# A change to a kernel

A Trainium2 kernel in raw Bass. Each change is traced through the code before it is run; then its result is given, and at the end why.

## The kernel

This version passes the check below. Parts that the changes do not touch are left out, as marked.

~~~python
import math
from contextlib import ExitStack
import numpy as np
import concourse.bass as bass
from concourse import mybir
F32 = mybir.dt.float32
F16 = mybir.dt.float16
BF16 = mybir.dt.bfloat16
I32 = mybir.dt.int32
U32 = mybir.dt.uint32
ALU = mybir.AluOpType
ACT = mybir.ActivationFunctionType
AX = mybir.AxisListType
def adaln_block(nc, x, wq, wk, wv, wo, wr, br, w1, b1, w2, b2, c, wmod, rope_cos, rope_sin, out):
    NB, T, M = x.shape
    H, D = wq.shape[1], wq.shape[2]
    P = 128
    TT = T // P
# ... lines 19 to 21 left out
    WS = 64.0
# ... lines 23 to 25 left out
    K = 2
    F = w1.shape[2]
    FC = F // P
    NTOK = NB * T
    NTT = NB * TT
    TILE = 2 * P
    NTILES = (K * NTOK + E * (TILE - 1)) // TILE
    ENTRIES = NTILES + 1
# ... lines 34 to 39 stand in the diff
        phase = [ctx]
        def sb(name, shape, dt=F32):
            return phase[0].enter_context(nc.sbuf_tensor(name, shape, dt))
        def ps(name, shape, dt=F32):
            return phase[0].enter_context(nc.psum_tensor(name, shape, dt))
        def sem(name):
            return ctx.enter_context(nc.semaphore(name))
        x_all = sb("x_all", [P, NB * TT, M])
        weights = sb("weights", [P, NTT, K])
        token_at = sb("token_at", [P, NTT, K])
# ... lines 50 to 58 left out
        y_rows = nc.dram_tensor("y_rows", [K * NTOK, M], F32).ap()
        mod_dram = nc.dram_tensor("mod_dram", [NB, 2 * M], F32).ap()
        phase[0] = attention = ExitStack()
# ... lines 62 to 69 left out
        mod_t = sb("mod_t", [P, 4, NB])
        mod_rows = sb("mod_rows", [NB, 2 * M])
# ... lines 72 to 74 left out
        guard_a, guard_b = start[0:NB, 0:2 * M], start[0:NB, 2 * M:4 * M]
        c_sb, silu_c, silu_ct = start[0:NB, 4 * M:5 * M], start[0:NB, 5 * M:6 * M], start[:, 6 * M:6 * M + NB]
        b_rows = start[0:E * FC + E, 6 * M + NB:7 * M + NB]
# ... lines 78 to 108 left out
        rows = [sb(f"rows{k}", [P, K, TT, RW]) for k in range(2)]
# ... lines 110 to 121 left out
        top_f = sb("top_f", [P, TT, K])
# ... lines 123 to 127 left out
        one_hot = sb("one_hot", [P, TT * K, E])
# ... lines 129 to 133 left out
        place_k = sb("place_k", [P, TT * K, E])
        place_f = sb("place_f", [P, TT * K])
        place = [sb(f"place{k}", [P, TT * K], I32) for k in range(2)]
# ... lines 137 to 148 left out
        names = """w_in c_in wv_in const_in x_in0 x_in1 ga_in0 ga_in1 consts_ready ones_ready silu_done ct_done
# ... lines 150 to 156 left out
            place_f_done place_ready table_step tail_filled0 tail_filled1 gates_in b_turned b_ready w_ex_in0 w_ex_in1
            ex_hi_done ex_split b_in tile_in0 tile_in1 tile_in2 tile_in3 tile_in4 tile_in5 tile_in6 tile_in7
            places_ready t_done x_hi_done x_split up_done gelu_done hid_hi_done hid_split down_done y_cols_done back_done y_step
            y_stored0 y_stored1 y_stored2 y_stored3 y_stored4 y_stored5 y_stored6 y_stored7 back_in0
            back_in1 back_in2 back_in3 first_done mix_done gated sum_done out_stored0 out_stored1
            out_stored2 out_stored3""".split()
        S = {n: sem(n) for n in names}
        def wait(e, name, value):
            if isinstance(value, int) and value <= 0:
                return
            e.wait_ge(S[name], value)
        counted = {}
        def alone(e, name, value):
            if isinstance(value, int):
                wait(e, name, value)
            else:
                if e not in counted:
                    counted[e] = e.alloc_register("awaited")
                e.reg_mov(counted[e], value)
                e.wait_ge(S["consts_ready"], 1)
                e.wait_ge(S[name], counted[e])
        def iterations(e, body):
            def live(n):
                return [0 <= n + d < NB for d in (2, 1, 0, -1, -2, -3, -4, -5, -6)]
            for n in range(-2, 8):
                body(n // 2, n % 2, live(n))
            with e.Fori(4, NB // 2 - 1) as half:
                for parity in range(2):
                    body(half, parity, [True] * 9)
            for n in range(NB - 2, NB + 6):
                body(n // 2, n % 2, live(n))
# ... lines 188 to 200 left out
        def cap(v, most):
            return min(v, most) if isinstance(v, int) else v
        block = attention.enter_context(nc.Block())
        def fill_tails(e, k):
            e.wait_ge(S["table_step"], 1)
            e.wait_ge(S["filled"], 16 * SPARE)
            for expert in range(k, E, 2):
                end = e.value_load(counts_i[0:1, expert:expert + 1], min_val=0, max_val=NTOK)
                e.dma_start(x_rows[bass.ds(end + expert * REGION, TILE), :].rearrange("(p s) c -> p s c", p=P),
                            filler[:, :, :]).then_inc(S[f"tail_filled{k}"], 16)
            e.wait_ge(S[f"tail_filled{k}"], 16 * E // 2)
        @block.sync
        def _(sp):
            sp.dma_start(c_sb, c).then_inc(S["c_in"], 16)
            sp.dma_start(wmod_sb, wmod).then_inc(S["c_in"], 16)
            sp.dma_start(x_all[:, 0:TT, :], x[0].rearrange("(t p) m -> p t m", p=P)).then_inc(S["x_in0"], 16)
            sp.dma_start(x_all[:, TT:2 * TT, :], x[1].rearrange("(t p) m -> p t m", p=P)).then_inc(S["x_in1"], 16)
# ... lines 218 to 230 left out
            for k in range(2):
                mine = slice(k * E // 2, (k + 1) * E // 2)
# ... lines 233 to 242 left out
            sp.dma_start(mod_dram, mod_rows[:, :]).then_inc(S["mod_stored"], 16)
            sp.wait_ge(S["mod_stored"], 16)
            for parity in range(2):
                sp.dma_start(ga_b[parity][:, :], mod_dram[parity:parity + 1, 0:M].broadcast_to([P, M]))\
                    .then_inc(S[f"ga_in{parity}"], 16)
            xv = x.rearrange("b (t p) m -> p (b t) m", p=P)
            with sp.Fori(1, NB // 2) as half:
                for parity in range(2):
                    sp.wait_ge(S[f"x_in{parity}"], 16 * half)
                    sp.dma_start(x_all[:, bass.ds(half * (2 * TT) + parity * TT, TT), :],
                                 xv[:, bass.ds(half * (2 * TT) + parity * TT, TT), :])\
                        .then_inc(S[f"x_in{parity}"], 16)
            with sp.Fori(1, NB // 2) as half:
                for parity in range(2):
                    row = bass.ds(half * 2 + parity, 1)
                    alone(sp, "x2_done", 4 * half + 2 * parity - 2)
                    sp.wait_ge(S[f"ga_in{parity}"], 16 * half)
                    sp.dma_start(ga_b[parity][:, :], mod_dram[row, 0:M].broadcast_to([P, M]))\
                        .then_inc(S[f"ga_in{parity}"], 16)
            fill_tails(sp, 0)
        @block.gpsimd
        def _(pool):
            pool.memset(ident[:, :], 0.0).then_inc(S["consts_ready"], 1)
            pool.memset(ident_bf[:, :], 0.0).then_inc(S["consts_ready"], 1)
            pool.memset(causal_bf[:, :], 0.0).then_inc(S["consts_ready"], 1)
            pool.wait_ge(S["consts_ready"], 3)
            for tile in (ident, ident_bf):
                pool.affine_select(out=tile[:, :], in_=tile[:, :], compare_op=ALU.not_equal, fill=1.0,
                                   base=0, pattern=[[-1, P]], channel_multiplier=1).then_inc(S["consts_ready"], 1)
            pool.affine_select(out=causal_bf[:, :], in_=causal_bf[:, :], compare_op=ALU.is_ge, fill=MASKED,
# ... lines 273 to 279 stand in the diff
            pool.wait_ge(S["iota_done"], 2)
            pool.affine_select(out=before_bf[:, :], in_=before_bf[:, :], compare_op=ALU.is_ge, fill=1.0,
                               base=0, pattern=[[-1, P]], channel_multiplier=1).then_inc(S["iota_done"], 1)
            pool.memset(filler[:, :, M:RW], SKIP).then_inc(S["iota_done"], 1)
            pool.iota(base_e[:, :], pattern=[[REGION, E]], base=0, channel_multiplier=0,
                      allow_small_or_imprecise_dtypes=True).then_inc(S["iota_done"], 1)
            pool.memset(ones_e[:, :], 1.0).then_inc(S["iota_done"], 1)
            pool.iota(iota_t[:, :], pattern=[[1, ENTRIES]], base=0, channel_multiplier=0,
# ... lines 288 to 302 left out
            def body(half, parity, live):
                n = 2 * half + parity
                _, X, A, B, C, R, N2, RT, ST = live
                other = 1 - parity
                def roots():
                    ssq_in, r = ssq[other], rr[other]
                    wait(pool, "guess_done", 2 * (n + 1))
                    wait(pool, "sq_done", cap(NU * H * n, NU * H * NB))
                    pool.tensor_tensor(out=vx[:, 0:NU * H], in0=ssq_in[:, :], in1=rms_eps[:, :], op=ALU.add)\
                        .then_inc(S["chain_done"], 1)
                    wait(pool, "mv_done", cap(TT * (n + 2), TT * NB))
                    pool.tensor_tensor(out=vx[:, NU * H:NU * H + TT],
                                       in0=mv[other][:, :, 1:2].rearrange("p t o -> p (t o)"), in1=ln_eps[:, :],
                                       op=ALU.add).then_inc(S["chain_done"], 1)
                    wait(pool, "mv2_done", TT * (n - 3))
                    pool.tensor_tensor(out=vx[:, NU * H + TT:NCH],
                                       in0=mv2[parity][:, :, 1:2].rearrange("p t o -> p (t o)"), in1=ln_eps[:, :],
                                       op=ALU.add).then_inc(S["chain_done"], 1)
                    wait(pool, "chain_done", SUMS * (n + 2))
                    pool.tensor_tensor(out=half_vx[:, :], in0=vx[:, :], in1=minus_half[:, :], op=ALU.mult)\
                        .then_inc(S["newton_step"], 1)
                def newton():
                    r = rr[other]
                    wait(pool, "guess_done", 2 * (n + 2))
                    pool.tensor_tensor(out=correction[:, :], in0=guess[:, :], in1=guess[:, :], op=ALU.mult)\
                        .then_inc(S["newton_step"], 1)
                    wait(pool, "newton_step", 4 * (n + 1) + 2)
                    pool.tensor_tensor(out=correction[:, :], in0=correction[:, :], in1=half_vx[:, :], op=ALU.mult)\
                        .then_inc(S["newton_step"], 1)
                    wait(pool, "newton_step", 4 * (n + 1) + 3)
                    pool.tensor_tensor(out=correction[:, :], in0=correction[:, :], in1=three_halves[:, :], op=ALU.add)\
                        .then_inc(S["newton_step"], 1)
                    wait(pool, "newton_step", 4 * (n + 2))
                    wait(pool, "exp_done", cap(2 * H * (n - 2), 2 * H * NB))
                    wait(pool, "xn_ready", cap(TT * n, TT * NB))
                    wait(pool, "xn2_done", TT * (n - 5))
                    pool.tensor_tensor(out=r[:, :], in0=correction[:, :], in1=guess[:, :], op=ALU.mult)\
                        .then_inc(S["rr_done"], 1)
                def add(h):
                    u, heads = h // 2, slice(h % 2 * HH * D, (h % 2 + 1) * HH * D)
                    wait(pool, "rope_done", 2 * NU * n + h + 1)
                    pool.tensor_tensor(out=roped[parity][:, u, heads], in0=roped[parity][:, u, heads],
                                       in1=rope_b[:, u % 2, heads], op=ALU.add).then_inc(S["add_done"], 1)
                def scale_queries(t):
# ... lines 347 to 349 left out
                    r = rr[other][:, t * H:(t + 1) * H].rearrange("p (h o) -> p h o", o=1).to_broadcast([P, H, D])
                    pool.tensor_tensor(out=v, in0=v, in1=r, op=ALU.mult).then_inc(S["qs_done"], 1)
                def gated_residual():
# ... lines 353 to 356 left out
                    pool.tensor_tensor(out=a[:, :, :], in0=a[:, :, :],
                                       in1=ga_b[other][:, :].rearrange("p (o m) -> p o m", o=1)
                                           .to_broadcast([P, TT, M]), op=ALU.mult).then_inc(S["x2_done"], 1)
                    xs = x_all[:, bass.ds(TT * b, TT), :]
                    wait(pool, "x2_done", 2 * b + 1)
                    pool.tensor_tensor(out=xs, in0=xs, in1=a[:, :, :], op=ALU.add).then_inc(S["x2_done"], 1)
                def scatter(t):
                    b = n - 6
                    alone(pool, "place_ready", b + 1)
                    alone(pool, "rows_tagged", b + 1)
                    for j in range(K):
                        at = place[parity][:, t * K + j:t * K + j + 1]
                        pool.indirect_dma_start(
                            out=x_rows, out_offset=bass.IndirectOffsetOnAxis(ap=at, axis=0),
                            in_=rows[parity][:, j, t, :], in_offset=None).then_inc(S[f"scattered{parity}"], 16)
                if A:
                    add(0)
# ... lines 374 to 377 left out
                if A:
                    add(1)
# ... lines 380 to 383 left out
                if ST:
                    b = n - 6
                    wait(pool, "place_e_done", b + 1)
                    pe3 = place_e[:, :, :].rearrange("p t (o e) -> p t o e", o=1).to_broadcast([P, TT, K, E])
                    pool.tensor_tensor(out=place_k[:, :, :].rearrange("p (t j) e -> p t j e", j=K),
                                       in0=one_hot[:, :, :].rearrange("p (t j) e -> p t j e", j=K), in1=pe3,
                                       op=ALU.mult).then_inc(S["place_k_done"], 1)
                if A:
                    add(2)
                if B:
                    scale_queries(1)
                if A:
                    add(3)
                if RT:
                    b = n - 5
                    wait(pool, "route_step", STEPS * b + E_REC)
                    pool.tensor_tensor(out=score[:, :, :], in0=e_lg[:, :, :],
                                       in1=e_rec[:, :].rearrange("p (t o) -> p t o", o=1).to_broadcast([P, TT, E]),
                                       op=ALU.mult).then_inc(S["scored"], 1)
                if ST:
# ... lines 404 to 406 left out
                    w = weights[:, bass.ds(TT * b, TT), :]
                    pool.tensor_tensor(out=w[:, :, 1:2], in0=w[:, :, 0:1],
                                       in1=e_gap[:, :].rearrange("p (t o) -> p t o", o=1), op=ALU.mult)\
                        .then_inc(S["second_weight"], 1)
                if A:
                    add(4)
                if ST:
                    scatter(1)
                if A:
                    add(5)
# ... lines 417 to 428 left out
                if A:
                    add(6)
                if RT:
                    b = n - 5
                    oh = one_hot[:, :, :].rearrange("p (t j) e -> p t j e", j=K)
                    wait(pool, "route_step", STEPS * b + ONE_HOT)
                    wait(pool, "px_done", b)
                    pool.tensor_tensor(out=chosen[:, :, :], in0=oh[:, :, 0, :], in1=oh[:, :, 1, :], op=ALU.add)\
                        .then_inc(S["chose"], 1)
                    wait(pool, "chose", b + 1)
                    pool.tensor_tensor(out=counts[parity][:, :], in0=counts[other][:, :], in1=chosen[:, 0, :],
                                       op=ALU.add).then_inc(S["counted_a"], 1)
                    wait(pool, "counted_a", b + 1)
                    pool.tensor_tensor(out=counts[parity][:, :], in0=counts[parity][:, :], in1=chosen[:, 1, :],
                                       op=ALU.add).then_inc(S["counted"], 1)
                if A:
                    add(7)
                if RT:
                    b = n - 5
                    alone(pool, "rows_copied", b + 1)
                    pool.tensor_copy(rows[other][:, :, :, M:RW].rearrange("p j t o -> p j (t o)"),
                                     token_at[:, bass.ds(TT * b, TT), :].rearrange("p t j -> p j t"))\
                        .then_inc(S["rows_tagged"], 1)
            iterations(pool, body)
            for k in range(2):
                pool.wait_ge(S[f"scattered{k}"], 16 * TT * K * NB // 2)
        @block.scalar
        def _(act):
# ... lines 457 to 459 left out
            for k in range(2):
                nc.scalar.activation(wqk_hi[:, k * HD:(k + 1) * HD], roped[0][:, k, :], ACT.Copy, scale=WS)\
                    .then_inc(S["hi_done"], 1)
            act.wait_ge(S["wvt_done"], 1)
            nc.scalar.activation(roped[1][:, 0, :], UN[0][:, :], ACT.Copy).then_inc(S["wvt_ready"], 1)
            act.wait_ge(S["wvo_done"], 1)
            nc.scalar.activation(roped[1][:, 1, :], UN[1][:, :], ACT.Copy, scale=WS).then_inc(S["wvo_scaled"], 1)
            act.wait_ge(S["wvo_scaled"], 1)
            nc.scalar.activation(wvo_hi[:, :], roped[1][:, 1, :], ACT.Copy).then_inc(S["wvo_hi_done"], 1)
# ... lines 469 to 471 left out
            def body(half, parity, live):
                n = 2 * half + parity
                _, X, A, B, C, R, N2, RT, ST = live
                for h in range(H):
                    if C:
# ... lines 477 to 485 left out
                        nc.scalar.activation(probs[:, h % NPR, 0:T], SC[h % 2][:, 0:T], ACT.Exp,
                                             scale=r[:, kc:kc + 1]).then_inc(S["exp_done"], 1)
                        nc.scalar.activation(probs[:, h % NPR, T:T + P], SC[h % 2][:, T:T + P], ACT.Exp,
                                             scale=r[:, kc + H:kc + H + 1]).then_inc(S["exp_done"], 1)
                    if isinstance(n, int) and n in (0, 1):
                        staged, hi, _ = expert_weights(n, h)
                        wait(act, f"w_ex_in{n}", 32)
                        nc.scalar.activation(hi, staged, ACT.Copy, scale=WS).then_inc(S["ex_hi_done"], 1)
                    if X and h == H_AT:
# ... lines 495 to 497 left out
                        nc.scalar.activation(h_t[:, :], UN[1][:, 0:T], ACT.Identity,
                                             scale=mod_t[:, 1, bass.ds(b, 1)],
                                             bias=mod_t[:, 0, bass.ds(b, 1)]).then_inc(S["ht32_done"], 1)
                    if RT and h == H_AT:
                        b = n - 5
                        wait(act, "h2_back", b + 1)
                        if not isinstance(b, int) or b >= 2:
                            act.wait_ge(S[f"scattered{1 - parity}"], 16 * TT * K * (half + (parity - 7) // 2 + 1))
                        turned = UN[1][:, 4 * P:4 * P + T].rearrange("p (j t m) -> p j t m", j=1, t=TT)
                        nc.scalar.activation(rows[1 - parity][:, :, :, 0:M], turned.to_broadcast([P, K, TT, M]),
                                             ACT.Copy).then_inc(S["rows_copied"], 1)
# ... lines 509 to 544 left out
                    if B and h in VALUES:
# ... lines 546 to 548 left out
                        nc.scalar.activation(vals[1 - parity][:, t, :, 0:D],
                                             UN[1][:, :].rearrange("p (h c) -> p h c", h=H), ACT.Copy,
                                             scale=1.0 / WS).then_inc(S["vals_ready"], 1)
# ... lines 552 to 561 left out
                    if N2 and h == H2_AT:
# ... lines 563 to 566 left out
                        nc.scalar.activation(h2_t[:, :], UN[1][:, 0:T], ACT.Identity,
                                             scale=mod_t[:, 3, bass.ds(b, 1)],
                                             bias=mod_t[:, 2, bass.ds(b, 1)]).then_inc(S["h2t_copied"], 1)
# ... lines 570 to 572 left out
        def _(dve):
            dve.wait_ge(S["ct_done"], 1)
            nc.vector.tensor_copy(silu_ct, OP[0][:, 0:NB]).then_inc(S["ct_ready"], 1)
# ... lines 576 to 580 left out
            nc.vector.tensor_copy(mod_rows[:, :], SC[1][0:NB, 0:2 * M]).then_inc(S["mod_copied"], 1)
            dve.wait_ge(S["mod_copied"], 3)
            nc.vector.tensor_scalar(guard_a, mod_rows[:, :], 0.0, 2.0, ALU.is_ge, ALU.mult).then_inc(S["guard_done"], 1)
            nc.vector.scalar_tensor_tensor(out=guard_b, in0=mod_rows[:, :], scalar=-1.0, in1=mod_rows[:, :],
                                           op0=ALU.mult, op1=ALU.max).then_inc(S["guard_done"], 1)
# ... lines 586 to 588 left out
            nc.vector.scalar_tensor_tensor(out=mod_rows[:, :], in0=guard_b, scalar=0.25, in1=guard_a,
                                           op0=ALU.max, op1=ALU.mult).then_inc(S["guard_done"], 1)
# ... lines 591 to 603 left out
            def body(half, parity, live):
                n = 2 * half + parity
                L, X, A, _, C, R, N2, RT, ST = live
# ... lines 607 to 629 left out
                def route(b, step):
                    at = STEPS * b
                    def after(k):
                        own = alone if step in (TOP_S0, TOP_S1, TOP_I0, TOP_I1) else wait
# ... lines 634 to 672 left out
                def first_weight_den():
                    wait(dve, "gap_exp", n - 5)
                    nc.vector.tensor_scalar(w_den[:, :], e_gap[:, :], 1.0, None, ALU.add).then_inc(S["w_den_done"], 1)
# ... lines 676 to 723 left out
                for h in range(H):
# ... lines 725 to 736 left out
                    if A:
                        wait(dve, "sq_done", HH * (w + 1))
                        wait(dve, "tr_done", NU * (n - 1))
                        nc.vector.tensor_tensor(
# ... lines 741 to 743 left out
                            op=ALU.mult).then_inc(S["ropea_done"], 1)
# ... lines 745 to 751 left out
                    if A:
                        wait(dve, "add_done", w - 3)
                        nc.vector.tensor_tensor(
# ... lines 755 to 758 left out
                            op=ALU.mult).then_inc(S["rope_done"], 1)
# ... lines 760 to 819 left out
            link(nc.vector.tensor_reduce(out=tile_r[:, :], in_=behind, op=ALU.add, axis=AX.X))
            link(nc.vector.tensor_tensor(out=tile_r[:, :], in0=iota_t[:, :], in1=tile_r[:, :], op=ALU.subtract))
            link(nc.vector.tensor_scalar(tile_r[:, :], tile_r[:, :], float(TILE), None, ALU.mult))
            link(nc.vector.scalar_tensor_tensor(out=table[:, 1, :], in0=tile_e[:, :], scalar=float(REGION),
                                                in1=tile_r[:, :], op0=ALU.mult, op1=ALU.add))
            link(nc.vector.tensor_scalar(table[:, 0, :], tile_e[:, :], float(E - 1), None, ALU.min))
            link(nc.vector.tensor_scalar(table[:, 2, :], tile_e[:, :], float(E - 1), float(F), ALU.min, ALU.mult))
        @block.tensor
        def _(pe):
            pe.wait_ge(S["silu_done"], 1)
            pe.wait_ge(S["consts_ready"], 6)
            nc.tensor.transpose(OP[0][:, 0:NB], silu_c, ident[0:NB, 0:NB]).then_inc(S["ct_done"], 1)
            pe.wait_ge(S["ct_ready"], 1)
            for k, j in enumerate((0, 1, 3, 4)):
                nc.tensor.matmul(SC[0][:, k * NB:(k + 1) * NB], wmod_sb[:, j * M:(j + 1) * M], silu_ct,
                                 start=True, stop=True)
            for k, j in enumerate((2, 5)):
                ins = nc.tensor.matmul(SC[1][0:NB, k * M:(k + 1) * M], silu_ct, wmod_sb[:, j * M:(j + 1) * M],
# ... lines 838 to 860 left out
            def body(half, parity, live):
                n = 2 * half + parity
                _, X, A, B, C, _, N2, RT, ST = live
# ... lines 864 to 876 left out
                for h in range(H):
# ... lines 878 to 880 left out
                    if C:
# ... lines 882 to 885 left out
                        mask = causal_bf[:, :].rearrange("p (o c) -> p o c", o=1).to_broadcast([P, TT, P])
# ... lines 887 to 891 left out
                    if A:
# ... lines 893 to 896 left out
                        if isinstance(n, int) and n == 0 and h == 0:
                            wait(pe, "split_done", 2)
                        wait(pe, "rope_done", w - 1)
                        toks = slice(t * P, (t + 1) * P)
# ... lines 901 to 904 left out
                    if (h == 0 and B) or (h == H_AT and X and not B) or (h == H2_AT and N2 and not B):
                        wait(pe, "h2t_copied", cap(n - 4, NB))
                        wait(pe, "ht32_done", cap(n + 1, NB))
# ... lines 908 to 928 left out
                    if B and h in VALUES:
                        b, t = n - 1, VALUES[h]
                        if isinstance(n, int) and n == 1:
# ... lines 932 to 936 left out
                        toks = slice(t * P, (t + 1) * P)
# ... lines 938 to 947 left out
                    if RT and h == H_AT:
# ... lines 949 to 951 left out
                        else:
                            wait(pe, "tr_copied", NU * NB)
# ... lines 954 to 967 left out
                    if RT and h == 1:
                        b = n - 5
                        wait(pe, "h2t_copied", b + 1)
                        wait(pe, "acc_done", cap(TT * (g - 2), TT * H * NB))
# ... lines 972 to 978 left out
                    if ST and h == 2:
                        b = n - 6
                        wait(pe, "counted", b + 1)
                        wait(pe, "acc_done", cap(TT * (g - 2), TT * H * NB))
                        wait(pe, "place_e_done", b)
                        dst = OP[1][:, BESIDE:BESIDE + TT * E]
                        both = counts[parity][:, :].rearrange("p (o e) -> p o e", o=1).to_broadcast([P, TT, E])
# ... lines 986 to 1000 left out
            iterations(pe, body)
            wait(pe, "counted", NB)
            wait(pe, "rows_copied", NB)
            wait(pe, "h2t_copied", NB)
            nc.tensor.matmul(UN[1][:, 0:E], ones_bf[:, :], counts[0][:, :], start=True, stop=True)\
                .then_inc(S["count_done"], 1)
        attention.close()
        phase[0] = late = ExitStack()
# ... lines 1009 to 1014 stand in the diff
        x_lo = [sb(f"x_lo{k}", [P, TILE], F16) for k in range(2)]
        hidden = [sb(f"hidden{k}", [P, FC, TILE]) for k in range(2)]
        hid_hi = [sb(f"hid_hi{k}", [P, FC, TILE], F16) for k in range(2)]
        hid_lo = [sb(f"hid_lo{k}", [P, FC, TILE], F16) for k in range(2)]
# ... lines 1019 to 1029 stand in the diff
            for n in range(1 - SLOTS, NTILES + 2):
                body(n // SLOTS, n % SLOTS, live(n))
        def round_of(turn, slot, d):
            return turn + (slot + d) // SLOTS, (slot + d) % SLOTS
        def entries(e, column):
            registers = [e.alloc_register(f"entry{k}") for k in range(SLOTS)]
            most = (E - 1, E * REGION + (SPARE - 1) * TILE, (E - 1) * F)[column]
            def value(slot):
                return e.snap(registers[slot % SLOTS], min_val=0, max_val=most)
            def fetch(slot, i):
                if not isinstance(i, int) or 0 <= i < NTILES:
                    e.reg_load(registers[slot % SLOTS], table[0:1, column, bass.ds(i, 1)])
            return value, fetch
        block = experts.enter_context(nc.Block())
        @block.sync
        def _(sp):
            first_row, fetch = entries(sp, 1)
            fetch(0, 0)
            def body(turn, slot, live):
                LOAD, _, _, _, _ = live
                if LOAD:
                    i = SLOTS * turn + slot + SLOTS - 1
                    before, at = round_of(turn, slot, SLOTS - 1)
                    alone(sp, "places_ready", i - SLOTS + 1)
# ... lines 1054 to 1062 stand in the diff
                _, _, _, _, BACK = live
                if BACK:
                    i = SLOTS * turn + slot - 2
                    at = (slot - 2) % SLOTS
                    alone(pool, "y_step", 2 * (i + 1))
                    for s in range(TS):
                        pool.indirect_dma_start(
                            out=y_rows, out_offset=bass.IndirectOffsetOnAxis(ap=place_y[at][:, s:s + 1], axis=0),
# ... lines 1071 to 1078 stand in the diff
            fetch(0, 0)
            def body(turn, slot, live):
                n = SLOTS * turn + slot
                _, T1, UPW, _, BACK = live
                parity, other = slot % 2, 1 - slot % 2
                if T1:
                    i = n + 1
                    wait(act, "t_done", i + 1)
                    wait(act, "up_done", FC * (i - 1))
                    nc.scalar.activation(x_hi[other][:, :], XT[0][:, 0:TILE], ACT.Copy).then_inc(S["x_hi_done"], 1)
                if BACK:
                    i = n - 2
                    wait(act, "down_done", i + 1)
                    wait(act, "back_done", i - 1)
                    nc.scalar.activation(y_cols[parity][:, :], DN[parity][:, 0:TILE], ACT.Identity, scale=1.0 / WS,
                                         bias=b_t[:, bass.ds(expert(slot - 2) + E * FC, 1)])\
                        .then_inc(S["y_cols_done"], 1)
                if UPW:
                    mine = expert(slot)
                    def gelu(k):
                        wait(act, "up_done", FC * n + k + 1)
                        wait(act, "hid_split", 2 * (n - 1))
                        nc.scalar.activation(hidden[parity][:, k, :], UP[k // 2][:, (k % 2) * 512:(k % 2) * 512 + TILE],
                                             ACT.Gelu, bias=b_t[:, bass.ds(mine * FC + k, 1)], scale=1.0 / WS)\
                            .then_inc(S["gelu_done"], 1)
                    def high(k):
                        pair = slice(k * FC // 2, (k + 1) * FC // 2)
                        wait(act, "gelu_done", FC * n + (k + 1) * FC // 2)
                        wait(act, "down_done", n - 1)
                        nc.scalar.activation(hid_hi[parity][:, pair, :], hidden[parity][:, pair, :], ACT.Copy)\
                            .then_inc(S["hid_hi_done"], 1)
                    for k in range(FC):
                        gelu(k)
                        if k == FC // 2:
                            high(0)
# ... lines 1114 to 1119 stand in the diff
                n = SLOTS * turn + slot
                _, T1, UPW, _, BACK = live
                parity, other = slot % 2, 1 - slot % 2
                if T1:
                    i = n + 1
                    wait(dve, "x_hi_done", i + 1)
                    wait(dve, "up_done", FC * (i - 1))
                    nc.vector.tensor_tensor(out=x_lo[other][:, :], in0=XT[0][:, 0:TILE], in1=x_hi[other][:, :],
                                            op=ALU.subtract).then_inc(S["x_split"], 1)
                    before, at = round_of(turn, slot, 1)
                    wait(dve, f"y_stored{at}", 16 * TS * before)
                    nc.vector.tensor_copy(place_y[at][:, :], tile_x[at][:, :, M:RW]
                                          .rearrange("p s o -> p (s o)")).then_inc(S["places_ready"], 1)
                if BACK:
                    i = n - 2
                    at = (slot - 2) % SLOTS
                    wait(dve, "back_done", i + 1)
                    nc.vector.tensor_scalar(y_pos[:, :, :].rearrange("p s m -> p (s m)"), YR[:, 0:TILE], 0.0, None,
                                            ALU.max).then_inc(S["y_step"], 1)
                    wait(dve, "y_step", 2 * i + 1)
                    nc.vector.scalar_tensor_tensor(out=y_out[at][:, :, :].rearrange("p s m -> p (s m)"),
                                                   in0=YR[:, 0:TILE], scalar=0.0,
                                                   in1=y_pos[:, :, :].rearrange("p s m -> p (s m)"),
                                                   op0=ALU.min, op1=ALU.add).then_inc(S["y_step"], 1)
                if UPW:
                    for k in range(2):
                        pair = slice(k * FC // 2, (k + 1) * FC // 2)
                        wait(dve, "hid_hi_done", 2 * n + k + 1)
                        wait(dve, "down_done", n - 1)
                        nc.vector.tensor_tensor(out=hid_lo[parity][:, pair, :], in0=hidden[parity][:, pair, :],
# ... lines 1150 to 1155 stand in the diff
            fetch(0, 0)
            def body(turn, slot, live):
                n = SLOTS * turn + slot
                _, T1, UPW, DOWN, BACK = live
                parity, other = slot % 2, 1 - slot % 2
                if T1:
                    i = n + 1
                    before, at = round_of(turn, slot, 1)
                    wait(pe, f"tile_in{at}", 16 * (before + 1))
                    wait(pe, "x_split", i)
                    for s in range(TS):
                        ins = nc.tensor.transpose(XT[0][:, s * P:(s + 1) * P], tile_x[at][:, s, 0:M], ident[:, :])
                    ins.then_inc(S["t_done"], 1)
                if UPW:
                    mine = columns_of(slot)
                    wait(pe, "x_split", n + 1)
                    for k in range(FC):
                        wait(pe, "gelu_done", FC * (n - 1) + k + 1)
                        dst = UP[k // 2][:, (k % 2) * 512:(k % 2) * 512 + TILE]
                        cols = bass.ds(mine + k * P, P)
                        nc.tensor.matmul(dst, w1_hi[:, cols], x_hi[parity][:, :], start=True, stop=False)
                        nc.tensor.matmul(dst, w1_hi[:, cols], x_lo[parity][:, :], start=False, stop=False)
                        nc.tensor.matmul(dst, w1_lo[:, cols], x_hi[parity][:, :], start=False, stop=True)\
                            .then_inc(S["up_done"], 1)
                    fetch(slot + 1, n + 1)
                if BACK:
                    i = n - 2
                    wait(pe, "y_cols_done", i + 1)
                    wait(pe, "y_step", 2 * i)
                    for s in range(TS):
                        ins = nc.tensor.transpose(YR[:, s * M:(s + 1) * M], y_cols[parity][:, s * P:(s + 1) * P],
                                                  ident[:, :])
                    ins.then_inc(S["back_done"], 1)
                if DOWN:
                    i = n - 1
                    mine = columns_of(slot - 1)
                    wait(pe, "y_cols_done", i - 1)
                    wait(pe, "hid_split", 2 * (i + 1))
                    dst = DN[other][:, 0:TILE]
                    for k in range(FC):
                        cols = bass.ds(mine + k * M, M)
                        nc.tensor.matmul(dst, w2_hi[:, cols], hid_hi[other][:, k, :], start=(k == 0), stop=False)
                        nc.tensor.matmul(dst, w2_hi[:, cols], hid_lo[other][:, k, :], start=False, stop=False)
                        ins = nc.tensor.matmul(dst, w2_lo[:, cols], hid_hi[other][:, k, :], start=False,
                                               stop=(k == FC - 1))
# ... lines 1201 to 1291 stand in the diff
def rope_tables(length, width, base=1250.0):
    half = width // 2
    pos = np.arange(length, dtype=np.float32)[:, None]
    freqs = np.power(np.float32(base), -np.arange(half, dtype=np.float32) / np.float32(half)).astype(np.float32)
    rad = (pos * freqs[None, :]).astype(np.float32)
    cos, sin = np.cos(rad).astype(np.float32), np.sin(rad).astype(np.float32)
    return cos, np.concatenate([-sin, sin], axis=1)
# ... lines 1299 to 1312 left out
~~~

## The check

Each version is built for the chip and then run in the instruction-level simulator with its race detector on. The run must end, and the outputs must be finite and agree with the reference within bounds. A version can fail by a data race, a semaphore race, a deadlock, NaN or inf, wrong values, a read of memory that it has not written, or a refusal by the build. The simulator fills memory that was never written with NaN and refuses most reads of bytes that still belong to an earlier tile.

## Change 1, to the kernel above

~~~diff
--- before.py
+++ after.py
@@ -34,6 +34,9 @@
     SPARE = NTILES - K * NTOK // TILE
     REGION = NTOK + TILE
     RW = M + 1
+    GROUP = 2
+    GT = GROUP * TT
+    GROUPS = NB // GROUP
     SKIP = float(1 << 20)
     ctx = ExitStack()
     with ctx:
@@ -273,7 +276,8 @@
                                base=0, pattern=[[1, P]], channel_multiplier=-1).then_inc(S["consts_ready"], 1)
             pool.memset(before_bf[:, :], 0.0).then_inc(S["iota_done"], 1)
             pool.memset(filler[:, :, :], 0.0).then_inc(S["iota_done"], 1)
-            pool.iota(token_at[:, :, :], pattern=[[P, NTT], [NTOK, K]], base=0, channel_multiplier=1,
+            pool.iota(token_at[:, :, :].rearrange("p (n g) j -> p n g j", g=GT),
+                      pattern=[[P * GT * K, GROUPS], [K, GT], [1, K]], base=0, channel_multiplier=GT * K,
                       allow_small_or_imprecise_dtypes=True).then_inc(S["iota_done"], 1)
             pool.iota(iota_e[:, :], pattern=[[1, E]], base=0, channel_multiplier=0,
                       allow_small_or_imprecise_dtypes=True).then_inc(S["iota_done"], 1)
@@ -1009,6 +1013,7 @@
         gb_all = sb("gb_all", [P, NB, M])
         phase[0] = experts = ExitStack()
         SLOTS = 8
+        GATE_STEPS = 8
         tile_x = [sb(f"tile_x{k}", [P, TILE // P, RW]) for k in range(SLOTS)]
         place_y = [sb(f"place_y{k}", [P, TILE // P], I32) for k in range(SLOTS)]
         x_hi = [sb(f"x_hi{k}", [P, TILE], F16) for k in range(2)]
@@ -1019,11 +1024,19 @@
         y_cols = [sb(f"y_cols{k}", [P, TILE]) for k in range(2)]
         y_pos = sb("y_pos", [P, TILE // P, M])
         y_out = [sb(f"y_out{k}", [P, TILE // P, M]) for k in range(SLOTS)]
+        CS = 4
+        back = [sb(f"back{k}", [P, GT, K, M]) for k in range(CS)]
+        gated = [sb(f"gated{k}", [P, GT, M]) for k in range(2)]
+        sums = [sb(f"sums{k}", [P, GT, M]) for k in range(CS)]
         XT = [ps(f"xt{k}", [P, 512]) for k in range(1)]
         UP = [ps(f"up{k}", [P, 1024]) for k in range(2)]
         DN = [ps(f"down{k}", [P, 512]) for k in range(2)]
         YR = ps("y_turned", [P, 512])
         TS = TILE // P
+        first = [UP[0][:, k * 512:k * 512 + GT * M].rearrange("p (g m) -> p g m", g=GT) for k in range(2)]
+        mixed = [UP[1][:, k * 512:k * 512 + GT * M].rearrange("p (g m) -> p g m", g=GT) for k in range(2)]
+        def weight(n, g, k):
+            return weights[:, GT * n + g:GT * n + g + 1, k:k + 1].rearrange("p o k -> p (o k)")
         def tiles(e, body):
             def live(n):
                 return [0 <= n + d < NTILES for d in (SLOTS - 1, 1, 0, -1, -2)]
@@ -1054,9 +1067,17 @@
                     sp.dma_start(tile_x[at][:, :, :], x_rows[bass.ds(first_row(at), TILE), :]
                                  .rearrange("(p s) c -> p s c", p=P)).then_inc(S[f"tile_in{at}"], 16)
                     fetch(at + 1, i + 1)
+                    if SLOTS <= i < SLOTS + GATE_STEPS:
+                        few = slice((i - SLOTS) * NB // GATE_STEPS, (i - SLOTS + 1) * NB // GATE_STEPS)
+                        sp.dma_start(gb_all[:, few, :], mod_dram[few, M:2 * M].rearrange("(o b) m -> o b m", o=1)
+                                     .broadcast_to([P, NB // GATE_STEPS, M])).then_inc(S["gates_in"], 16)
             tiles(sp, body)
-            sp.dma_start(gb_all[:, :, :], mod_dram[:, M:2 * M].rearrange("(o b) m -> o b m", o=1)
-                         .broadcast_to([P, NB, M])).then_inc(S["gates_in"], 16)
+            for k in range(SLOTS):
+                sp.wait_ge(S[f"y_stored{k}"], 16 * TS * ((NTILES - k + SLOTS - 1) // SLOTS))
+            yv = y_rows.rearrange("(n p g j) m -> n p g j m", p=P, g=GT, j=K)
+            for n in range(GROUPS):
+                wait(sp, "sum_done", n - CS + 1)
+                sp.dma_start(back[n % CS][:, :, :, :], yv[n]).then_inc(S[f"back_in{n % CS}"], 16)
         @block.gpsimd
         def _(pool):
             def body(turn, slot, live):
@@ -1071,8 +1092,11 @@
                             in_=y_out[at][:, s, :], in_offset=None, bounds_check=K * NTOK - 1, oob_is_err=False)\
                             .then_inc(S[f"y_stored{at}"], 16)
             tiles(pool, body)
-            for k in range(SLOTS):
-                pool.wait_ge(S[f"y_stored{k}"], 16 * TS * ((NTILES - k + SLOTS - 1) // SLOTS))
+            for n in range(GROUPS):
+                wait(pool, "gated", n + 1)
+                wait(pool, f"out_stored{n % CS}", 16 * (n // CS))
+                pool.tensor_tensor(out=sums[n % CS][:, :, :], in0=gated[n % 2][:, :, :],
+                                   in1=x_all[:, GT * n:GT * (n + 1), :], op=ALU.add).then_inc(S["sum_done"], 1)
         @block.scalar
         def _(act):
             expert, fetch = entries(act, 0)
@@ -1114,6 +1138,24 @@
                             fetch(slot + 1, n + 1)
                     high(1)
             tiles(act, body)
+            ov = out.rearrange("b (t p) m -> p (b t) m", p=P)
+            def store(n):
+                wait(act, "sum_done", n + 1)
+                act.dma_start(ov[:, GT * n:GT * (n + 1), :], sums[n % CS][:, :, :])\
+                    .then_inc(S[f"out_stored{n % CS}"], 16)
+            wait(act, "hid_hi_done", 2 * NTILES)
+            for n in range(GROUPS):
+                act.wait_ge(S[f"back_in{n % CS}"], 16 * (n // CS + 1))
+                wait(act, "mix_done", GT * (n - 1))
+                for g in range(GT):
+                    nc.scalar.activation(first[n % 2][:, g, :], back[n % CS][:, g, 0, :], ACT.Copy,
+                                         scale=weight(n, g, 0)).then_inc(S["first_done"], 1)
+                if n >= 2:
+                    store(n - 2)
+            for n in range(GROUPS - 2, GROUPS):
+                store(n)
+            for k in range(CS):
+                act.wait_ge(S[f"out_stored{k}"], 16 * GROUPS // CS)
         @block.vector
         def _(dve):
             def body(turn, slot, live):
@@ -1150,6 +1192,26 @@
                                                 in1=hid_hi[parity][:, pair, :], op=ALU.subtract)\
                             .then_inc(S["hid_split"], 1)
             tiles(dve, body)
+            dve.wait_ge(S["gates_in"], 16 * GATE_STEPS)
+            def gate(n):
+                wait(dve, "mix_done", GT * (n + 1))
+                wait(dve, "sum_done", n - 1)
+                nc.vector.tensor_tensor(
+                    out=gated[n % 2][:, :, :].rearrange("p (b t) m -> p b t m", b=GROUP),
+                    in0=mixed[n % 2].rearrange("p (b t) m -> p b t m", b=GROUP),
+                    in1=gb_all[:, GROUP * n:GROUP * (n + 1), :].rearrange("p b (o m) -> p b o m", o=1)
+                        .to_broadcast([P, GROUP, TT, M]), op=ALU.mult).then_inc(S["gated"], 1)
+            for n in range(GROUPS):
+                wait(dve, f"back_in{n % CS}", 16 * (n // CS + 1))
+                wait(dve, "gated", n - 1)
+                for g in range(GT):
+                    wait(dve, "first_done", GT * n + g + 1)
+                    nc.vector.scalar_tensor_tensor(out=mixed[n % 2][:, g, :], in0=back[n % CS][:, g, 1, :],
+                                                   scalar=weight(n, g, 1), in1=first[n % 2][:, g, :],
+                                                   op0=ALU.mult, op1=ALU.add).then_inc(S["mix_done"], 1)
+                if n >= 1:
+                    gate(n - 1)
+            gate(GROUPS - 1)
         @block.tensor
         def _(pe):
             columns_of, fetch = entries(pe, 2)
@@ -1201,91 +1263,6 @@
                     ins.then_inc(S["down_done"], 1)
             tiles(pe, body)
         experts.close()
-        phase[0] = last = ExitStack()
-        GROUP = 2
-        GT = GROUP * TT
-        SLOTS = 4
-        GROUPS = NB // GROUP
-        back = [[sb(f"back{j}{k}", [P, GT, M]) for k in range(SLOTS)] for j in range(K)]
-        first = [sb(f"first{k}", [P, GT, M]) for k in range(2)]
-        mixed = [sb(f"mixed{k}", [P, GT, M]) for k in range(2)]
-        sums = [sb(f"sums{k}", [P, GT, M]) for k in range(SLOTS)]
-        block = last.enter_context(nc.Block())
-        def groups(e, body):
-            for n in range(SLOTS + 1):
-                body(n // SLOTS, n % SLOTS)
-            with e.Fori(1, GROUPS // SLOTS - 1) as turn:
-                for d in range(1, SLOTS + 1):
-                    body(turn + d // SLOTS, d % SLOTS)
-            for n in range(GROUPS - SLOTS + 1, GROUPS):
-                body(n // SLOTS, n % SLOTS)
-        def weight(n, g, k):
-            return weights[:, bass.ds(GT * n + g, 1), k:k + 1].rearrange("p o k -> p (o k)")
-        @block.sync
-        def _(sp):
-            yv = y_rows.rearrange("(j g p) m -> j p g m", j=K, p=P)
-            def body(turn, slot):
-                n = SLOTS * turn + slot
-                alone(sp, "sum_done", n - SLOTS + 1)
-                for j in range(K):
-                    sp.dma_start(back[j][slot][:, :, :], yv[j, :, bass.ds(n * GT, GT), :])\
-                        .then_inc(S[f"back_in{slot}"], 16)
-            groups(sp, body)
-        @block.scalar
-        def _(act):
-            ov = out.rearrange("b (t p) m -> p (b t) m", p=P)
-            def store(turn, slot):
-                n = SLOTS * turn + slot
-                wait(act, "sum_done", n + 1)
-                act.dma_start(ov[:, bass.ds(GT * n, GT), :], sums[slot][:, :, :])\
-                    .then_inc(S[f"out_stored{slot}"], 16)
-            def body(turn, slot):
-                n = SLOTS * turn + slot
-                act.wait_ge(S[f"back_in{slot}"], 16 * K * (turn + 1))
-                wait(act, "mix_done", GT * (n - 1))
-                for g in range(GT):
-                    nc.scalar.activation(first[slot % 2][:, g, :], back[0][slot][:, g, :], ACT.Copy,
-                                         scale=weight(n, g, 0)).then_inc(S["first_done"], 1)
-                if not isinstance(turn, int) or n >= 2:
-                    store(turn + (slot - 2) // SLOTS, (slot - 2) % SLOTS)
-            groups(act, body)
-            for n in range(GROUPS - 2, GROUPS):
-                store(n // SLOTS, n % SLOTS)
-            for k in range(SLOTS):
-                act.wait_ge(S[f"out_stored{k}"], 16 * GROUPS // SLOTS)
-        @block.gpsimd
-        def _(pool):
-            pool.wait_ge(S["gates_in"], 16)
-            def body(turn, slot):
-                n = SLOTS * turn + slot
-                wait(pool, "mix_done", GT * (n + 1))
-                mix = mixed[slot % 2][:, :, :].rearrange("p (b t) m -> p b t m", b=GROUP)
-                pool.tensor_tensor(out=mix, in0=mix, in1=gb_all[:, bass.ds(GROUP * n, GROUP), :]
-                                   .rearrange("p b (o m) -> p b o m", o=1)
-                                   .to_broadcast([P, GROUP, TT, M]), op=ALU.mult).then_inc(S["gated"], 1)
-            groups(pool, body)
-        @block.vector
-        def _(dve):
-            def residual(turn, slot):
-                n = SLOTS * turn + slot
-                wait(dve, "gated", n + 1)
-                wait(dve, f"out_stored{slot}", 16 * turn)
-                nc.vector.tensor_tensor(out=sums[slot][:, :, :], in0=mixed[slot % 2][:, :, :],
-                                        in1=x_all[:, bass.ds(GT * n, GT), :], op=ALU.add).then_inc(S["sum_done"], 1)
-            def body(turn, slot):
-                n = SLOTS * turn + slot
-                dve.wait_ge(S[f"back_in{slot}"], 16 * K * (turn + 1))
-                wait(dve, "sum_done", n - 1)
-                for g in range(GT):
-                    wait(dve, "first_done", GT * n + g + 1)
-                    nc.vector.scalar_tensor_tensor(out=mixed[slot % 2][:, g, :], in0=back[1][slot][:, g, :],
-                                                   scalar=weight(n, g, 1), in1=first[slot % 2][:, g, :],
-                                                   op0=ALU.mult, op1=ALU.add).then_inc(S["mix_done"], 1)
-                if not isinstance(turn, int) or n >= 1:
-                    residual(turn + (slot - 1) // SLOTS, (slot - 1) % SLOTS)
-            groups(dve, body)
-            residual((GROUPS - 1) // SLOTS, (GROUPS - 1) % SLOTS)
-        last.close()
         late.close()
 _INS = ["L0_attn_x", "L0_attn_wq", "L0_attn_wk", "L0_attn_wv", "L0_attn_wo", "L0_ffn_Wr", "L0_ffn_br",
         "L0_ffn_W1", "L0_ffn_b1", "L0_ffn_W2", "L0_ffn_b2", "L0_c", "L0_wmod"]
~~~

### Trace

1. The diff, in order.
 - Constants `GROUP`, `GT`, `GROUPS` move to the top.
 - `token_at` gets a new iota numbering.
 - `GATE_STEPS = 8`. New SBUF tiles in the experts phase: `back` (4), `gated` (2), `sums` (4).
 - New PSUM views: `first` in `UP[0]` and `mixed` in `UP[1]`.
 - Sync: eight small `gb_all` loads during the tiles, the `y_stored` waits, then loads of `back`.
 - Pool: the residual add into `sums`.
 - Scalar: `first` and the stores. Vector: `mixed` and `gate`.
 - The old last block is removed with all its waits.

2. Shapes. The `y_cols` transpose takes 128 columns against `ident[:, :]`, and writes `YR[:, s*M:(s+1)*M]` from [M, 128] data held in `[P, TILE]`, so M = 128. T = 256 fits `UN[1][:, 4 * P:4 * P + T]` and `counts` over two chosen tiles, so TT = 2, GT = 4 and GT*M = 512 fp32. That is exactly one 2 KiB bank. `first[0]` is bank 0 of `UP[0]` and `first[1]` is its bank 1. `mixed` takes the two banks of `UP[1]`. PSUM stays at 1+4+2+1 = 8 banks.

3. Does the new numbering agree with the new load? `token_at[p, n*4+g, j]` = 1024n + 8p + 2g + j. `"(n p g j) m -> n p g j m"` puts the row (n,p,g,j) at 1024n + 8p + 2g + j. These are equal, each number is used once, and the top is K*NTOK - 1, within the scatter's `bounds_check`. `SKIP` still lies above. This closes.

4. Gate loads. The printed `tiles` is a Python range from 1-SLOTS to NTILES+1, so `i` is an int and `SLOTS <= i < SLOTS + GATE_STEPS` is legal. i = 8 loads batches 0..NB/8-1 and i = 15 the last ones. NTILES is at least 2*NB, enough for i = 15 with the NB that `iterations` needs. The old final wait `16 * GROUPS // SLOTS` already wanted NB to be a multiple of 8. Eight DMAs share `gates_in`, and the only wait is for the full 128, so no partial sum can meet it. This closes.

5. DRAM order of `y_rows`. Pool's scatters raise `y_stored{k}`, and sync now waits for `16 * TS * ((NTILES - k + SLOTS - 1) // SLOTS)` on all eight before it loads `yv[0]`. Every scatter has then landed. Pool no longer waits itself, but its last work depends on `back`, which depends on those waits.

6. `back` reuse. Load n+4 waits for `sum_done` n+1. Sum n waits for `gated` n+1, gate n for `mix_done` 4(n+1), and each mix for its `first_done`. So both readers of `back[n % 4]` have finished. Both have also passed their wait for 16*(n//4+1), so load n+4 cannot help meet that wait. n = 0 is met by 16, n = 4 by 32, and the last group by 16*GROUPS/4. This closes.

7. `gated`, `sums` and `mixed`. Gate 2 writes `gated[0]` after `sum_done` 1, which is Pool's read of gate 0. Pool at n = 4 waits for `out_stored0` 16, which is store 0. Mix 2 writes `mixed[0]` after `gated` 1, which is gate 0's read. Each wait matches its reader.

8. Can the chain stop? Scalar at n = 2 needs `mix_done` 4, which Vector reaches from `first_done` 4. Then `store(0)` needs `sum_done` 1, hence gate 0, which Vector issues after the mixes of group 1, which need `first_done` 8, already given. At a middle n, `store(n-2)` needs gate n-2, issued after mix n-1, while Scalar has finished first n-1. At the end `gate(GROUPS - 1)` and the two last stores follow. No cycle exists.

9. Handover of `UP`. Scalar waits for `hid_hi_done` 2*NTILES. Each `high` waited for the `gelu_done` of its half, and each gelu for its `up_done`, so PE's writes and Scalar's reads are over before `first[0]` is written. Vector's first write to `mixed` follows `first_done` 1, hence the same wait. This closes.

10. Operands. `scalar_tensor_tensor` takes `back` from SBUF, one PSUM tensor `first`, and a pointer scalar from `weights`. `gate` takes one PSUM tensor. PSUM outputs are fp32. Pool touches only `gated`, `x_all` and `sums`, all SBUF. These are legal. Growth in SBUF is 16 + 4 + 8 = 28 KiB per partition; the total cannot be formed, as NB, E and F are not printed.

11. Banks, group 0. Scalar issues four activations into `first[0][:, g, :]`, columns 0-127, 128-255, 256-383 and 384-511 of the same bank. Between them there is no wait. Each raises `first_done`. Vector waits `GT * n + g + 1`: for g = 0 that is 1. It then reads columns 0-127 of that bank. Is Scalar's write g = 1 ordered against this read? Scalar's only wait on Vector in the group is `wait(act, "mix_done", GT * (n - 1))`, negative at n = 0. Nothing orders them. The Trainium skill's page on PSUM says that two engines on one bank × quadrant collide even at disjoint columns, and that the chip raises an error instead of stalling.

12. Could the wait for `gates_in` hide this? Those loads ended early in the tiles, and it orders nothing with Scalar. At n = 2, `mix_done` 4 separates group 2 from group 0 only; inside group 2 the write g = 1 and the read g = 0 are again free of each other. With n = 5, bank 1 shows the same. Parity separates neighbouring groups, not the four pieces of one group.

13. Did this exist before? The old `first` and `mixed` were SBUF tiles, where piecewise signalling at disjoint columns is harmless. In the printed expert code each `UP` product has its own 512-column bank, and `XT` is read by Vector only after `x_hi_done`. The new pipeline is the place where two engines share a bank piece by piece. `mixed` is touched by Vector alone and is clean.

14. Weighing. Numbering, slot reuse, counts and progress all hold. The one fault is the unordered Scalar write and Vector read in one bank of `UP[0]`, in every group from n = 0 on. The bytes are disjoint, so values would stay right in a model without banks; the forecast rests on the check counting bank conflicts. The expected failure is a data race of the bank kind, first met at group 0 between `first` g = 1 and mix g = 0.

Verdict before the run: it fails with a data race (chance of passing: 23 in 100).

### Result

The version failed with a data race.

~~~text
PsumBankConflict: PSUM bank conflict (core 0): DVE READ(up0) and the earlier Activation WRITE(up0) both use PSUM bank 1, partitions 0-31, and nothing orders them: the earlier instruction is Activation instruction #2592 and engine DVE is only synchronized with Activation instructions through #2589.
Prior Instruction I-13966 : ACT Activation out=[dt.float32@up0_set+384:[[1024, 128], [1, 128]]] in=[dt.float32@back0_set+768:[[1024, 128], [1, 128]], 0, dt.float32@weights_set+6:[[128, 128], [1, 1]], 0] func=ActivationFunctionType.Copy  update:S[first_done]++1
Current Instruction I-15148 : DVE TensorScalarPtr wait:S[first_done]>=1 out=[dt.float32@up1_set:[[1024, 128], [1, 128]]] in=[dt.float32@back0_set+128:[[1024, 128], [1, 128]], dt.float32@weights_set+1:[[128, 128], [1, 1]], dt.float32@up0_set:[[1024, 128], [1, 128]]] op0=AluOpType.mult reverse0=False op1=AluOpType.add reverse1=False apply_transpose=False is_tensor_scalar_addr=False is_scalar_tensor_tensor=True is_tensor_tensor_scan=False negate_second_output=False  update:S[mix_done]++1
~~~

## Trying a fix

Step 11 found this. Activation #2592 is the write g = 3 of group 0 (`up0_set+384`, `weights_set+6`); the DVE read is g = 0, ordered only through #2589 by `first_done` >= 1. Bank 1 is `first[0]`, after `XT`. The wait must cover all `GT` writes.

~~~diff
--- before.py
+++ after.py
@@ -1205,6 +1205,6 @@
                 wait(dve, f"back_in{n % CS}", 16 * (n // CS + 1))
                 wait(dve, "gated", n - 1)
+                wait(dve, "first_done", GT * (n + 1))
                 for g in range(GT):
-                    wait(dve, "first_done", GT * n + g + 1)
                     nc.vector.scalar_tensor_tensor(out=mixed[n % 2][:, g, :], in0=back[n % CS][:, g, 1, :],
                                                    scalar=weight(n, g, 1), in1=first[n % 2][:, g, :],
~~~

Waiting for `GT * (n + 1)` puts all four Scalar writes of a group before Vector's first read of that bank. In the other direction `mix_done` at `GT * (n - 1)` already frees the bank, and group n + 1 uses the other one. Scalar issues a group's four writes without an inner wait, so no cycle arises. What remains is a fault elsewhere in the large change, such as the handover from the tiles, that this stop hid. Chance of passing: 87 in 100.

The patched version passed the check.

The pass confirms that one wait for `GT * (n + 1)` before the mixes orders the reported read, and that no other fault stopped this check; the patched version was not run on a chip. It cures the fault. It gives up the overlap in which Vector mixed early pieces while Scalar wrote later ones of the same group; neighbouring groups may still overlap, as their banks differ. The printed lines show no other place to mend.

## Why change 1 failed

The deciding rule is in the Trainium skill's page on PSUM: two engines on one bank × quadrant conflict even at disjoint columns. Before the change `first` was an SBUF tile, where the same stepwise wait was safe.

A chip would be harmed when the accesses overlap (not run): the page reports `PSUM_COLLISION` and mostly wrong data for the colliding read, here Vector's; a write that collides only with a read landed intact.

The trace in hindsight. Step 11 decided it, and step 13 correctly explained why the SBUF tiles had been safe.

One detail differs from the run. Step 14 says "first met at group 0 between `first` g = 1 and mix g = 0". The message names the g = 3 write against mix g = 0; the g = 1 and g = 2 writes are equally unordered.

The result settles step 14's doubt whether the check counts bank conflicts at disjoint columns: it does. The pass of the patched version is consistent with the closures of numbering, slot reuse, counts and progress in steps 3 to 9. The SBUF total that step 10 could not form evidently fits.

To carry over. When a tile signalled piece by piece between two engines moves from SBUF into PSUM, check whether its pieces share a bank and quadrant. If they do, a wait for the reader's own piece is not enough: every later write to that bank and quadrant must also be ordered against the read. The reader can wait for the writer's last piece there, the writer can wait for the read before its next piece, or the pieces can go to different banks.
